# A change to a kernel

A Trainium2 kernel in raw Bass. Each change is traced through the code before it is run; then its result is given, and at the end why.

## The inputs

From the reference program:

~~~python
kernel_name = 'mk_xattn_seq_d2_seqx_r4_5fe2f9'
~~~

The reference program's inputs, by name, type and shape:

~~~text
x: float32 [32, 256, 256]
ctx_1024: float32 [32, 120, 256]
L0_xattn_Wq: float32 [256, 256]
L0_xattn_bq: float32 [256]
L0_xattn_Wk: float32 [256, 256]
L0_xattn_bk: float32 [256]
L0_xattn_Wv: float32 [256, 256]
L0_xattn_bv: float32 [256]
L0_xattn_Wo: float32 [256, 256]
L0_xattn_bo: float32 [256]
L0_xattn_W1: float32 [256, 1024]
L0_xattn_b1: float32 [1024]
L0_xattn_W2: float32 [1024, 256]
L0_xattn_b2: float32 [256]
L0_xattn_ln_q_g: float32 [256]
L0_xattn_ln_q_b: float32 [256]
L0_xattn_ln_ff_g: float32 [256]
L0_xattn_ln_ff_b: float32 [256]
L1_xattn_gamma: float32 [256]
L1_xattn_beta: float32 [256]
~~~

## The kernel

This version passes the check below. Parts that the changes do not touch are left out, as marked.

~~~python
from collections import namedtuple
from contextlib import ExitStack
import concourse.bass as bass
from concourse import mybir
F32 = mybir.dt.float32
F32R = mybir.dt.float32r
ALU = mybir.AluOpType
ACT = mybir.ActivationFunctionType
AX = mybir.AxisListType
Batch = namedtuple("Batch", "half slot")
def number(b):
    return 2 * b.half + b.slot
def done(b, per=1, k=None):
    return per * number(b) + (per if k is None else k)
def wait(eng, sem, count):
    if not isinstance(count, int) or count > 0:
        eng.wait_ge(sem, count)
def build(nc, x, ctx, Wq, bq, Wk, bk, Wv, bv, Wo, bo, W1, b1, W2, b2,
          ln_q_g, ln_q_b, ln_ff_g, ln_ff_b, gamma, beta, out):
    P = 128
    B, LQ, D = x.shape
    LK = ctx.shape[1]
    FF = W1.shape[1]
    H = 16
    DH = D // H
    QT = LQ // P
    KD = D // P
    PAIRS = H // 2
    NU = FF // (2 * P)
    BANK = 512
    VW = 32
    KVW = D + 2
    PARTS = 3
    LN_EPS = 1e-5
    Z_EPS = 1e-6
    SCALE = float(DH) ** -0.5
    assert QT == 2 and KD == 2 and B % 2 == 0 and B >= 10 and QT * D == BANK and SCALE == 0.25
    es = ExitStack()
    with es:
        def sb(name, shape, dt=F32):
            return es.enter_context(nc.sbuf_tensor(name, shape, dt))
        def sem(name):
            return es.enter_context(nc.semaphore(name))
# ... lines 44 to 60 left out
        cs = sb("cs", [LK, 2, D])
# ... lines 62 to 66 left out
        xn = sb("xn", [P, QT, D])
        xT_hi, xT_lo = sb("xT_hi", [P, KD, LQ], F32R), sb("xT_lo", [P, KD, LQ], F32R)
        cT_hi, cT_lo = sb("cT_hi", [P, KD, LK], F32R), sb("cT_lo", [P, KD, LK], F32R)
        q_hi, q_lo = sb("q_hi", [P, KD, LQ], F32R), sb("q_lo", [P, KD, LQ], F32R)
        k_rows = sb("k_rows", [LK, D])
        k_hi, k_lo = sb("k_hi", [P, KD, LK], F32R), sb("k_lo", [P, KD, LK], F32R)
        q_stack = sb("q_stack", [P, PAIRS, LQ], F32R)
        k_stack = sb("k_stack", [P, 2, PAIRS, LK], F32R)
        v_aug = sb("v_aug", [LK, 2, H, VW])
        neg_max = sb("neg_max", [P, QT, H])
        max_parts = sb("max_parts", [P, QT, 4 * PAIRS], F32R)
        max_T = sb("max_T", [4 * PAIRS, LQ], F32R)
        probs = sb("probs", [LK, H, LQ])
        aug = sb("aug", [P, H // 4, LQ])
        den_inv = sb("den_inv", [P, QT, H])
        cn = sb("cn", [P, QT, D])
        cnT_hi, cnT_lo = sb("cnT_hi", [P, KD, LQ], F32R), sb("cnT_lo", [P, KD, LQ], F32R)
        c_min, c_exp, k_phi = sb("c_min", [LK, D]), sb("c_exp", [LK, D]), sb("k_phi", [LK, D])
        c_hi, c_lo = sb("c_hi", [LK, KVW], F32R), sb("c_lo", [LK, KVW], F32R)
        kp_hi, kp_lo = sb("kp_hi", [LK, D], F32R), sb("kp_lo", [LK, D], F32R)
        kv_hi, kv_lo = sb("kv_hi", [P, 2, KD, KVW], F32R), sb("kv_lo", [P, 2, KD, KVW], F32R)
        x1, hn = sb("x1", [P, QT, D]), sb("hn", [P, QT, D])
        x1_b2 = sb("x1_b2", [P, 2, QT, D])
        hT_hi, hT_lo = sb("hT_hi", [P, KD, LQ], F32R), sb("hT_lo", [P, KD, LQ], F32R)
        th = sb("th", [P, 2, BANK])
        act_f = sb("act_f", [P, NU, BANK])
        a_hi, a_lo = sb("a_hi", [P, NU, BANK], F32R), sb("a_lo", [P, NU, BANK], F32R)
        x2_tiles = sb("x2_tiles", [P, 4, QT, D])
        x2, x2_min, x2_exp, q_phi = (x2_tiles[:, i] for i in range(4))
        qpT_hi, qpT_lo = sb("qpT_hi", [P, KD, LQ], F32R), sb("qpT_lo", [P, KD, LQ], F32R)
        z_den, z_inv = sb("z_den", [P, QT]), sb("z_inv", [P, QT])
        x3_tiles = sb("x3_tiles", [P, 4, QT, D])
        x3, y, yg, y_out = (x3_tiles[:, i] for i in range(4))
        mean_rstd, shift = sb("mean_rstd", [P, 3, QT]), sb("shift", [P, 3, QT])
        wq_raw = hn
        rows = probs[0:1].rearrange("o h q -> o (h q)")[:, 0:4 * D]
        b1_row = probs[0:1].rearrange("o h q -> o (h q)")[:, 4 * D:4 * D + FF]
        bq_row = probs[0:1].rearrange("o h q -> o (h q)")[:, 4 * D + FF:5 * D + FF]
        w1_in = act_f[:].rearrange("p u (i n) -> p (u i n)", i=2).rearrange("p (k n) -> p k n", k=KD)
        w2_in = x2_tiles[:].rearrange("p i t e -> p (i t e)").rearrange("p (c n) -> p c n", n=D)
        wqkvo_in = x3_tiles[:].rearrange("p i t e -> p (i t e)").rearrange("p (i k n) -> p i k n", i=4, k=KD)
        S = es.enter_context(nc.psum_tensor("S", [P, 4, BANK], F32))
        X = es.enter_context(nc.psum_tensor("X", [P, 4, BANK], F32))
        wq_loaded, wkv_loaded, small_loaded, w2_loaded, dense_small_loaded = (
            sem(n) for n in ("wq_loaded", "wkv_loaded", "small_loaded", "w2_loaded", "dense_small_loaded"))
        gain_loaded, wo_w1_loaded = sem("gain_loaded"), sem("wo_w1_loaded")
# ... lines 113 to 115 left out
        bq_ps, b1_ps, rows_ps, w_hid, dense_hid, gain_set, proj_set = (
            sem(n) for n in ("bq_ps", "b1_ps", "rows_ps", "w_hid", "dense_hid", "gain_set", "proj_set"))
        q_tilt_set, ff_tilt_set, q_tilt_spread, wq_set, wq_hid, wq_split, w1_set = (
            sem(n) for n in ("q_tilt_set", "ff_tilt_set", "q_tilt_spread", "wq_set", "wq_hid", "wq_split", "w1_set"))
        dense_spread, dense_set = sem("dense_spread"), sem("dense_set")
        x_loaded = [sem(f"x_loaded{i}") for i in range(2)]
        c_loaded = [sem(f"c_loaded{i}") for i in range(2)]
        q_stacked, k_stacked, max_stacked, stored = (sem(n) for n in ("q_stacked", "k_stacked", "max_stacked", "stored"))
        xT_ps, cT_ps, q_ps, k_ps, kv_rows_ps, kv_ps, s_ps, maxT_ps, st_ps, pv_ps, aug_ps = (
            sem(n) for n in ("xT_ps", "cT_ps", "q_ps", "k_ps", "kv_rows_ps", "kv_ps", "s_ps", "maxT_ps", "st_ps", "pv_ps",
                             "aug_ps"))
        cnT_ps, wo_ps, hT_ps, f1_ps, f2_ps, qpT_ps, la_ps = (
            sem(n) for n in ("cnT_ps", "wo_ps", "hT_ps", "f1_ps", "f2_ps", "qpT_ps", "la_ps"))
        xT_hid, cT_hid, q_hid, k_hid, k_copied, v_copied, c_exped, kv_hid, probs_set, aug_set = (
            sem(n) for n in ("xT_hid", "cT_hid", "q_hid", "k_hid", "k_copied", "v_copied", "c_exped", "kv_hid", "probs_set",
                             "aug_set"))
        cnT_hid, hT_hid, th_set, a_hid, x2_exped, qpT_hid = (
            sem(n) for n in ("cnT_hid", "hT_hid", "th_set", "a_hid", "x2_exped", "qpT_hid"))
        stat1, mv1, xn_set, xT_split, cT_split, q_split, k_split, k_phi_set, kp_hid, kp_split, kv_split = (
            sem(n) for n in ("stat1", "mv1", "xn_set", "xT_split", "cT_split", "q_split", "k_split", "k_phi_set", "kp_hid",
                             "kp_split", "kv_split"))
        max_set, max_hid, max_split, maxT_set, den_set, cn_set, cnT_split = (
            sem(n) for n in ("max_set", "max_hid", "max_split", "maxT_set", "den_set", "cn_set", "cnT_split"))
        x1_set, stat2, mv2, hn_set, hT_split, act_set, x2_set, q_phi_set, qpT_split, z_set, z_inved, x3_set, stat3, mv3 = (
            sem(n) for n in ("x1_set", "stat2", "mv2", "hn_set", "hT_split", "act_set", "x2_set", "q_phi_set", "qpT_split",
                             "z_set", "z_inved", "x3_set", "stat3", "mv3"))
        c_mined, c_hid, c_split, x_bo_set, var1, rstd1, var2, rstd2, x1_b2_set, a_split, x2_mined, var3, rstd3 = (
            sem(n) for n in ("c_mined", "c_hid", "c_split", "x_bo_set", "var1", "rstd1", "var2", "rstd2", "x1_b2_set",
                             "a_split", "x2_mined", "var3", "rstd3"))
# ... lines 145 to 147 left out
        SMALL_COUNT, DENSE_SMALL_COUNT, FIXED_COUNT = 16 * 3, 16 * 8, 4
        block = es.enter_context(nc.Block())
        def periods(eng, period, set_up_projections=None):
            def line(n):
                return [Batch(m // 2, m % 2) if 0 <= m < B else None for m in (n + 1, n, n - 1, n - 2, n - 3, n - 4)]
            for n in range(-1, 6):
                period(eng, *line(n))
                if n == -1 and set_up_projections is not None:
                    set_up_projections()
            with eng.Fori(0, B // 2 - 4) as j:
                period(eng, Batch(j + 3, 1), Batch(j + 3, 0), Batch(j + 2, 1), Batch(j + 2, 0), Batch(j + 1, 1), Batch(j + 1, 0))
                period(eng, Batch(j + 4, 0), Batch(j + 3, 1), Batch(j + 3, 0), Batch(j + 2, 1), Batch(j + 2, 0), Batch(j + 1, 1))
            for n in range(B - 2, B + 4):
                period(eng, *line(n))
        raw, permuted = "p (g j r) -> p g r j", "p (g r j) -> p g r j"
        def chunks(w, order):
            return [w[:, k, 0:D].rearrange(order, g=KD, r=2 * DH) for k in range(KD)]
        def settled(eng):
            eng.sem_inc(passed)
        def is_first(b):
            return isinstance(b.half, int) and b == Batch(0, 0)
        @block.sync
        def _(sp):
            def load_x(b):
                for sem_ in (x_bo_set, xn_set):
                    wait(sp, sem_, number(b) - 1)
                sp.dma_start(xs[:, b.slot], x[bass.ds(number(b), 1)].rearrange("b (t p) d -> p (b t) d", p=P)
                             ).then_inc(x_loaded[b.slot], 16)
            def load_c(b):
                for sem_ in (cT_ps, k_phi_set, c_split):
                    wait(sp, sem_, number(b) - 1)
                sp.dma_start(cs[:, b.slot], ctx[bass.ds(number(b), 1)].rearrange("b k d -> k (b d)")
                             ).then_inc(c_loaded[b.slot], 16)
            def load_weight(dst, w, sem_):
                sp.dma_start(dst, w.rearrange("(k p) n -> p k n", p=P)).then_inc(sem_, 16)
            def load_columns(i, v, sem_):
                sp.dma_start(cols[:, i], v.rearrange("(k p) -> p k", p=P), allow_slow_non_contiguous=True).then_inc(sem_, 16)
            load_weight(wqkvo_in[:, 0], Wq, wq_loaded)
            load_x(Batch(0, 0))
# ... lines 187 to 190 left out
            load_weight(wqkvo_in[:, 2], Wv, wkv_loaded)
            sp.dma_start(bq_row, bq.rearrange("(a d) -> a d", a=1)).then_inc(small_loaded, 16)
            for g in range(KD):
                sp.dma_start(cols[:, 1, g:g + 1], bk[g * P:(g + 1) * P].rearrange("(j r o) -> r j o", r=2 * DH, o=1),
                             allow_slow_non_contiguous=True).then_inc(small_loaded, 16)
            load_x(Batch(0, 1))
            load_c(Batch(0, 1))
            load_weight(wqkvo_in[:, 3], Wo, wo_w1_loaded)
            load_weight(w1_in, W1, wo_w1_loaded)
            for i, v in ((2, bv), (5, ln_ff_g), (6, ln_ff_b)):
                load_columns(i, v, dense_small_loaded)
            sp.dma_start(b1_row, b1.rearrange("(a d) -> a d", a=1)).then_inc(dense_small_loaded, 16)
            for i, v in enumerate((bo, b2, gamma, beta)):
                sp.dma_start(rows[:, i * D:(i + 1) * D], v.rearrange("(a d) -> a d", a=1)).then_inc(dense_small_loaded, 16)
            load_weight(w2_in, W2, w2_loaded)
            def store(d):
                sp.wait_ge(y_out_set, done(d))
                sp.dma_start(out[bass.ds(number(d), 1)].rearrange("b (t p) d -> p (b t) d", p=P), y_out
                             ).then_inc(stored, 16)
            def period(sp, g, f, a, b, d, e):
                new = g is not None and not (isinstance(g.half, int) and g.half == 0)
                if a is not None:
                    sp.wait_ge(maxT_set, done(a))
                    sp.dma_start(q_stack[96:100].bitcast(F32), max_T[:].bitcast(F32)).then_inc(max_stacked, 16)
                if new:
                    load_x(g)
                    load_c(g)
                if f is not None:
                    if is_first(f):
                        sp.wait_ge(k_fixed, 3)
                    if a is not None:
                        sp.wait_ge(st_ps, done(a, PAIRS))
                        settled(sp)
                    sp.wait_ge(k_split, done(f))
                    settled(sp)
                    for part, src in enumerate((k_hi, k_lo, k_hi)):
                        for ab in range(2):
                            r = 32 * part + DH * ab
                            sp.dma_start(k_stack[r:r + DH, ab].bitcast(F32), src[64 * ab:64 * ab + 64].bitcast(F32)
                                         ).then_inc(k_stacked, 16)
                    sp.wait_ge(q_split, done(f))
                    for part, src in enumerate((q_hi, q_hi, q_lo)):
                        sp.dma_start(q_stack[32 * part:32 * part + 32].bitcast(F32), src[:].bitcast(F32)
                                     ).then_inc(q_stacked, 16)
                if e is not None:
                    store(e)
            periods(sp, period)
            sp.wait_ge(stored, 16 * B)
        K_DMAS, Q_DMAS = PARTS * 2, PARTS
        @block.tensor
        def _(pe):
            def split_mm(out_, stat, mov, n):
                parts = [(c, s, m) for c in range(n) for s, m in ((0, 1), (1, 0), (0, 0))]
                for i, (c, s, m) in enumerate(parts):
                    last = nc.tensor.matmul(out_, stat(c, s), mov(c, m), start=(i == 0), stop=(i == len(parts) - 1))
                return last
            pe.wait_ge(ident_set, 2)
            def query_tilt():
                pe.wait_ge(wq_loaded, 16)
                pe.wait_ge(q_tilt_spread, 1)
                pe.wait_ge(small_loaded, SMALL_COUNT)
                for k in range(KD):
                    nc.tensor.matmul(S[:, 3, 0:D], q_tilt_wide[:, k], wqkvo_in[:, 0, k], start=(k == 0), stop=False)
                nc.tensor.matmul(S[:, 3, 0:D], q_tilt_row[:], bq_row, start=False, stop=True).then_inc(bq_ps, 1)
            def ffn_tilt():
                pe.wait_ge(wo_w1_loaded, 16 * 2)
                pe.wait_ge(dense_small_loaded, DENSE_SMALL_COUNT)
                pe.wait_ge(dense_spread, 1)
                for i in range(2):
                    n = slice(i * BANK, (i + 1) * BANK)
                    for k in range(KD):
                        nc.tensor.matmul(S[:, i], ff_tilt_wide[:, k], w1_in[:, k, n], start=(k == 0), stop=False)
                    last = nc.tensor.matmul(S[:, i], ff_tilt_row[:], b1_row[:, n], start=False, stop=True)
                last.then_inc(b1_ps, 1)
            def spread_rows():
                pe.wait_ge(dense_spread, 1)
                for k in range(KD):
                    nc.tensor.matmul(S[:, 2, 0:D], bv_wide[:, k], wqkvo_in[:, 3, k], start=(k == 0), stop=False)
                nc.tensor.matmul(S[:, 2, 0:D], ones[0:1, 0:P], rows[:, 0:D], start=False, stop=True)
                for i, o in ((1, S[:, 2, D:2 * D]), (2, S[:, 3, 0:D]), (3, S[:, 3, D:2 * D])):
                    last = nc.tensor.matmul(o, ones[0:1, 0:P], rows[:, i * D:(i + 1) * D], start=True, stop=True)
                last.then_inc(rows_ps, 1)
            def rows_to_columns(out_, src):
                for k in range(KD):
                    for t in range(QT):
                        last = nc.tensor.transpose(out_[:, k * LQ + t * P:k * LQ + (t + 1) * P],
                                                   src[:, t, k * P:(k + 1) * P], ident[:])
                return last
            def context_columns(f, a, d, e):
                pe.wait_ge(c_loaded[f.slot], 16 * (f.half + 1))
                if e is not None:
                    pe.wait_ge(x2_set, done(e))
                elif d is not None:
                    pe.wait_ge(x1_set, done(d))
                elif a is not None:
                    pe.wait_ge(cT_split, done(a))
                for k in range(KD):
                    last = nc.tensor.transpose(X[:, 0, k * LK:(k + 1) * LK], cs[:, f.slot, k * P:(k + 1) * P],
                                               ident[0:LK, 0:LK])
                last.then_inc(cT_ps, 1)
            def q_phi_columns(e, a):
                pe.wait_ge(q_phi_set, done(e))
                if a is not None:
                    pe.wait_ge(q_split, done(a))
                rows_to_columns(X[:, 1], q_phi).then_inc(qpT_ps, 1)
            def attention_rows(b):
                pe.wait_ge(aug_set, done(b, 2))
                pe.wait_ge(probs_set, done(b, PAIRS))
                for t in range(QT):
                    for G in range(H // 4):
                        last = nc.tensor.transpose(S[:, t, G * P:(G + 1) * P], aug[:, G, t * P:(t + 1) * P], ident[:])
                last.then_inc(aug_ps, 1)
            def project_kv(f, a, b):
                pe.wait_ge(cT_split, done(f))
                if b is not None:
                    pe.wait_ge(aug_set, done(b, 2))
                elif a is not None:
                    pe.wait_ge(v_copied, done(a))
                split_mm(X[0:LK, 3, 0:2 * D], lambda c, s: (cT_hi, cT_lo)[s][:, c],
                         lambda c, m: (wkv_hi, wkv_lo)[m][:, c], KD).then_inc(kv_rows_ps, 1)
            def linear_attention(e, b):
                pe.wait_ge(qpT_split, done(e))
                pe.wait_ge(kv_split, done(e, KD))
                if b is not None:
                    pe.wait_ge(probs_set, done(b, PAIRS))
                else:
                    pe.wait_ge(x3_set, number(e))
                for t in range(QT):
                    split_mm(S[:, 2 + t, 0:KVW], lambda c, s: (qpT_hi, qpT_lo)[s][:, c, t * P:(t + 1) * P],
                             lambda c, m: (kv_hi, kv_lo)[m][:, e.slot, c], KD).then_inc(la_ps, 1)
            def ffn_up(d, b, f, u, i):
                if u == 0 and i == 0:
# ... lines 323 to 339 left out
            def scores(a, b, e, t, half):
                if t == 0 and half == 0:
                    pe.wait_ge(k_stacked, 16 * K_DMAS * done(a))
                    pe.wait_ge(q_stacked, 16 * Q_DMAS * done(a))
                    if b is not None:
                        pe.wait_ge(cn_set, done(b))
                if t == 0 and half == 1 and e is not None:
                    pe.wait_ge(x3_set, done(e))
                if t > 0:
                    pe.wait_ge(max_set, done(a, 2 * QT, 2 * (t - 1) + half + 1))
                for p in range(half * PAIRS // 2, (half + 1) * PAIRS // 2):
                    last = nc.tensor.matmul(S[:, p // 2, (p % 2) * 2 * LK:(p % 2 + 1) * 2 * LK],
                                            q_stack[0:96, p, t * P:(t + 1) * P],
                                            k_stack[0:96, :, p], start=True, stop=True)
                last.then_inc(s_ps, 1)
            def attention_columns(b, f, d, e):
                pe.wait_ge(cn_set, done(b))
                if f is not None:
                    pe.wait_ge(cT_split, done(f))
                elif e is not None:
                    pe.wait_ge(x2_set, done(e))
                rows_to_columns(X[:, 0], cn).then_inc(cnT_ps, 1)
            def k_columns(f, a, e):
                pe.wait_ge(k_copied, done(f))
                if e is not None:
                    pe.wait_ge(qpT_split, done(e))
                elif a is not None:
                    pe.wait_ge(q_split, done(a))
                for g in range(KD):
                    last = nc.tensor.transpose(X[:, 1, g * LK:(g + 1) * LK], k_rows[:, g * P:(g + 1) * P], ident[0:LK, 0:LK])
                last.then_inc(k_ps, 1)
            def project_o(b):
                pe.wait_ge(cnT_split, done(b))
                for t in range(QT):
                    last = split_mm(X[:, 0, t * D:(t + 1) * D], lambda c, s: (cnT_hi, cnT_lo)[s][:, c, t * P:(t + 1) * P],
                                    lambda c, m: (wo_hi, wo_lo)[m][:, c], KD)
                last.then_inc(wo_ps, 1)
            def max_columns(a):
                pe.wait_ge(max_set, done(a, 2 * QT))
                pe.wait_ge(max_split, done(a))
                for t in range(QT):
                    last = nc.tensor.transpose(S[0:4 * PAIRS, 0, t * P:(t + 1) * P], max_parts[:, t].bitcast(F32), ident[:])
                last.then_inc(maxT_ps, 1)
            def x_columns(f):
                pe.wait_ge(xn_set, done(f))
                pe.wait_ge(k_split, done(f))
                rows_to_columns(X[:, 1], xn).then_inc(xT_ps, 1)
            def project_q(f):
                pe.wait_ge(xT_split, done(f))
                for g in range(KD):
                    last = split_mm(X[:, 1, g * LQ:(g + 1) * LQ],
                                    lambda c, s: (wq_hi, wq_lo)[s][:, c, g * P:(g + 1) * P],
                                    lambda c, m: (xT_hi, xT_lo)[m][:, c], KD)
                last.then_inc(q_ps, 1)
            def hidden_columns(b, a):
                pe.wait_ge(hn_set, done(b))
                if a is not None:
                    pe.wait_ge(max_set, done(a, 2 * QT, 2 * QT - 1))
                rows_to_columns(S[:, 1], hn).then_inc(hT_ps, 1)
            def linear_state(b, d, f):
                pe.wait_ge(kp_split, done(b))
                pe.wait_ge(c_split, done(b))
                if d is not None:
                    pe.wait_ge(act_set, done(d, NU))
                elif f is not None:
                    pe.wait_ge(v_copied, done(f))
                for c in range(KD):
                    split_mm(X[:, 2 + c, 0:KVW], lambda _, s: (kp_hi, kp_lo)[s][:, c * P:(c + 1) * P],
                             lambda _, m: (c_hi, c_lo)[m][:], 1).then_inc(kv_ps, 1)
            def ffn_down(d, b, e, u, t):
                if (u, t) == (0, 0) and b is not None:
                    pe.wait_ge(x1_set, done(b))
                elif (u, t) == (0, 0) and e is not None:
                    pe.wait_ge(x2_set, done(e))
                if t == 0:
                    pe.wait_ge(a_split, done(d, NU, u + 1))
# ... lines 416 to 424 left out
            def scores_T(a, b, p):
                if p == 0:
                    pe.wait_ge(max_stacked, 16 * done(a))
                    pe.wait_ge(maxT_set, done(a))
                    if b is not None:
                        pe.wait_ge(hT_split, done(b))
                if p >= 4:
                    pe.wait_ge(probs_set, done(a, PAIRS, p - 3))
                for ab in range(2):
                    last = nc.tensor.matmul(S[0:LK, p % 4, ab * LQ:(ab + 1) * LQ], k_stack[0:100, ab, p],
                                            q_stack[0:100, p], start=True, stop=True)
                last.then_inc(st_ps, 1)
            def attend(a, b, f, G):
                pe.wait_ge(probs_set, done(a, PAIRS, 2 * G + 2))
                if G == 0:
                    pe.wait_ge(v_copied, done(a))
                    if b is not None:
                        pe.wait_ge(kv_split, done(b, KD))
                    elif f is not None:
                        pe.wait_ge(v_copied, done(f))
                for c in range(4):
                    h = 4 * G + c
                    last = nc.tensor.matmul(X[32 * c:32 * c + VW, 2 + G // 2, (G % 2) * LQ:(G % 2 + 1) * LQ],
                                            v_aug[:, a.slot, h], probs[:, h], start=True, stop=True)
                if G % 2 == 1:
                    last.then_inc(pv_ps, 1)
            def period(pe, g, f, a, b, d, e):
                def up(u, halves=range(2)):
                    if d is not None:
                        for i in halves:
                            ffn_up(d, b, f, u, i)
                def down(u, tiles=range(QT)):
                    if d is not None:
                        for t in tiles:
                            ffn_down(d, b, e, u, t)
# ... lines 460 to 523 left out
        def _(act):
            def columns_hi(dst, bank):
                return nc.scalar.copy(dst[:], X[:, bank].rearrange("p (k q) -> p k q", k=KD))
            def dense_hi():
                act.wait_ge(wo_w1_loaded, 16 * 2)
                act.wait_ge(dense_small_loaded, DENSE_SMALL_COUNT)
                nc.scalar.copy(wo_hi[:], wqkvo_in[:, 3]).then_inc(dense_hid, 1)
                act.wait_ge(w1_set, 1)
                for k in range(KD):
                    nc.scalar.copy(w1_hi[:, k], w1_in[:, k]).then_inc(dense_hid, 1)
                act.wait_ge(w2_loaded, 16)
                nc.scalar.activation(w2_hi[:], w2_in, ACT.Identity, scale=0.5).then_inc(dense_hid, 1)
            def period(act, g, f, a, b, d, e):
                def copy_attention(i):
                    act.wait_ge(pv_ps, done(b, 2, i + 1))
                    nc.scalar.copy(aug[:, 2 * i:2 * i + 2], X[:, 2 + i].rearrange("p (g q) -> p g q", g=2)
                                   ).then_inc(aug_set, 1)
                def hidden_hi(u):
                    if d is not None:
                        act.wait_ge(act_set, done(d, NU, u + 1))
                        if u == 0:
                            wait(act, f2_ps, number(d))
                        nc.scalar.copy(a_hi[:, u], act_f[:, u]).then_inc(a_hid, 1)
                def gate(u):
                    if d is not None:
                        act.wait_ge(f1_ps, done(d, NU, u + 1))
                        wait(act, act_set, NU * number(d) + u - 1)
                        nc.scalar.activation(th[:, u % 2], X[:, 2 + u % 2], ACT.Tanh, scale=0.5).then_inc(th_set, 1)
                def normalise(i, dst, src):
                    for t in range(QT):
                        last = nc.scalar.activation(dst[:, t], src[:, t], ACT.Identity, bias=shift[:, i, t:t + 1],
                                                    scale=rstd[:, i, t:t + 1])
                    return last
                if e is not None:
                    act.wait_ge(x2_mined, done(e))
                    wait(act, q_phi_set, number(e))
                    nc.scalar.activation(x2_exp, x2_min, ACT.Exp).then_inc(x2_exped, 1)
                if b is not None:
                    wait(act, aug_ps, number(b))
                    copy_attention(0)
                    copy_attention(1)
                if f is not None:
                    act.wait_ge(cT_ps, done(f))
                    wait(act, kv_rows_ps, number(f))
                    nc.scalar.copy(cT_hi[:], X[:, 0, 0:KD * LK].rearrange("p (k q) -> p k q", k=KD)).then_inc(cT_hid, 1)
                if e is not None:
                    act.wait_ge(qpT_ps, done(e))
                    wait(act, la_ps, QT * number(e))
                    columns_hi(qpT_hi, 1).then_inc(qpT_hid, 1)
                if f is not None:
                    act.wait_ge(kv_rows_ps, done(f))
                    wait(act, k_ps, number(f))
                    nc.scalar.copy(k_rows[:], X[0:LK, 3, 0:D]).then_inc(k_copied, 1)
                    wait(act, pv_ps, 2 * (number(f) - 1))
                    for g_ in range(KD):
# ... lines 579 to 581 left out
                    last.then_inc(v_copied, 1)
                    act.wait_ge(shift1, done(f))
                    wait(act, xT_ps, number(f))
                    normalise(0, xn, xs[:, f.slot]).then_inc(xn_set, 1)
                if a is not None:
                    act.wait_ge(c_loaded[a.slot], 16 * (a.half + 1))
                    nc.scalar.activation(c_min[:], cs[:, a.slot], ACT.Relu, scale=-1.0).then_inc(c_mined, 1)
                    act.wait_ge(c_mined, done(a))
                    wait(act, k_phi_set, number(a))
                    nc.scalar.activation(c_exp[:], c_min[:], ACT.Exp, scale=-1.0).then_inc(c_exped, 1)
                if b is not None:
                    act.wait_ge(cnT_ps, done(b))
                    wait(act, wo_ps, number(b))
                    columns_hi(cnT_hi, 0).then_inc(cnT_hid, 1)
                gate(0)
                if f is not None:
# ... lines 598 to 626 left out
                if f is not None:
                    act.wait_ge(q_ps, done(f))
                    wait(act, q_stacked, 16 * Q_DMAS * number(f))
                    columns_hi(q_hi, 1).then_inc(q_hid, 1)
                    if is_first(f):
                        dense_hi()
                if b is not None:
                    wait(act, la_ps, QT * (number(b) - 1))
                    for c in range(KD):
                        act.wait_ge(kv_ps, done(b, KD, c + 1))
                        nc.scalar.copy(kv_hi[:, b.slot, c], X[:, 2 + c, 0:KVW]).then_inc(kv_hid, 1)
                if a is not None:
                    if is_first(a):
                        act.wait_ge(rows_ps, 1)
                    wait(act, pv_ps, 2 * number(a))
                    for p in range(PAIRS):
                        act.wait_ge(st_ps, done(a, PAIRS, p + 1))
                        nc.scalar.activation(probs[:, 2 * p:2 * p + 2], S[0:LK, p % 4].rearrange("k (h q) -> k h q", h=2),
                                             ACT.Exp).then_inc(probs_set, 1)
            act.wait_ge(wkv_loaded, 16 * 2)
            for dst, src in zip(chunks(wkv_hi, permuted), chunks(wqkvo_in[:, 1], raw)):
# ... lines 648 to 653 left out
        def _(dve):
            V = nc.vector
# ... lines 656 to 670 left out
            def set_up_projections():
                dve.wait_ge(wkv_loaded, 16 * 2)
                dve.wait_ge(w_hid, 1)
                for dst, src, hi in zip(chunks(wkv_lo, permuted), chunks(wqkvo_in[:, 1], raw), chunks(wkv_hi, permuted)):
                    V.tensor_tensor(dst, src, hi.bitcast(F32), ALU.subtract)
                dve.wait_ge(w_hid, 2)
                V.tensor_tensor(wkv_lo[:, :, D:2 * D], wqkvo_in[:, 2], wkv_hi[:, :, D:2 * D].bitcast(F32),
                                ALU.subtract).then_inc(proj_set, 1)
# ... lines 679 to 692 left out
            def max_row_ones():
                dve.wait_ge(fixed_set, 1)
                V.memset(k_stack[96:98, 0].bitcast(F32), 1.0).then_inc(k_fixed, 1)
                V.memset(k_stack[96:100, 1].bitcast(F32), 1.0).then_inc(k_fixed, 1)
                dve.wait_ge(k_fixed, 2)
                V.memset(k_stack[96:98, 1].bitcast(F32), 0.0).then_inc(k_fixed, 1)
            def spread_dense():
                dve.wait_ge(dense_small_loaded, DENSE_SMALL_COUNT)
                V.tensor_tensor(tilt[:, 1], cols[:, 6], cols[:, 5], ALU.subtract).then_inc(ff_tilt_set, 1)
                for k in range(KD):
                    V.tensor_scalar(bv_wide[:, k], ones[:, 0:P], cols[:, 2, k:k + 1], None, ALU.mult)
                dve.wait_ge(ff_tilt_set, 1)
                for k in range(KD):
                    last = V.tensor_scalar(ff_tilt_wide[:, k], ones[:, 0:P], tilt[:, 1, k:k + 1], 1.0 / D, ALU.mult, ALU.mult)
                last.then_inc(dense_spread, 1)
# ... lines 708 to 722 left out
            def dense_rows():
                dve.wait_ge(rows_ps, 1)
                V.tensor_copy(bo_all[:], S[:, 2, 0:D])
                V.tensor_copy(b2_all[:], S[:, 2, D:2 * D])
                V.tensor_copy(gamma_all[:], S[:, 3, 0:D])
                V.tensor_copy(beta_all[:], S[:, 3, D:2 * D]).then_inc(dense_set, 1)
            def row_stats(i, src, stat_sem):
                for t in range(QT):
                    last = V.bn_stats(stats[:, i, t], src[:, t])
                last.then_inc(stat_sem, 1)
            def mean_variance(i, stat_sem, mv_sem, b):
                dve.wait_ge(stat_sem, done(b))
                settled(dve)
                for t in range(QT):
                    last = V.bn_aggr(mv[:, i, t], stats[:, i, t])
                last.then_inc(mv_sem, 1)
            def lo_part(dst, src, hi):
                return V.tensor_tensor(dst, src, hi.bitcast(F32), ALU.subtract)
            def bank(b):
                return X[:, b].rearrange("p (k q) -> p k q", k=KD)
            def flat(tile):
                return tile.rearrange("p t e -> p (t e)")
            def maxima(a, t, half):
                dve.wait_ge(s_ps, done(a, 2 * QT, 2 * t + half + 1))
                banks = slice(2 * half, 2 * half + 2)
                V.tensor_reduce(neg_max[:, t].rearrange("p (b h) -> p b h", b=4)[:, banks],
                                S[:, banks, 0:4 * LK].rearrange("p b (h k) -> p b h k", h=4),
                                axis=AX.X, op=ALU.max, negate=True).then_inc(max_set, 1)
            def hidden(d, u):
                dve.wait_ge(th_set, done(d, NU, u + 1))
                wait(dve, a_split, NU * number(d))
                V.scalar_tensor_tensor(out=act_f[:, u], in0=th[:, u % 2], scalar=1.0, in1=X[:, 2 + u % 2],
                                       op0=ALU.add, op1=ALU.mult).then_inc(act_set, 1)
            def residual_out(e):
                dve.wait_ge(la_ps, done(e, QT))
                V.tensor_scalar(z_den[:], S[:, 2:4, D], Z_EPS, None, ALU.add).then_inc(z_set, 1)
                dve.wait_ge(z_set, done(e))
                V.reciprocal(z_inv[:], z_den[:]).then_inc(z_inved, 1)
                dve.wait_ge(z_inved, done(e))
                wait(dve, y_set, number(e))
                for t in range(QT):
                    last = V.scalar_tensor_tensor(out=x3[:, t], in0=S[:, 2 + t, 0:D], scalar=z_inv[:, t:t + 1],
                                                  in1=x2[:, t], op0=ALU.mult, op1=ALU.add)
                last.then_inc(x3_set, 1)
# ... lines 767 to 776 left out
                        last = V.tensor_tensor(cn[:, t, g * P:(g + 1) * P].rearrange("p (j a e) -> p j a e", a=2, e=DH),
                                               val, inv[:, :, :, None].to_broadcast([P, H // 4, 2, DH]), ALU.mult)
                last.then_inc(cn_set, 1)
            def elu_x2(e):
                dve.wait_ge(f2_ps, done(e))
                dve.wait_ge(x1_b2_set, done(e))
                V.tensor_tensor(x2, bank(0), x1_b2[:, e.slot], ALU.add).then_inc(x2_set, 1)
                dve.wait_ge(x2_set, done(e))
                wait(dve, x2_exped, number(e))
                V.tensor_scalar(x2_min, x2, 0.0, None, ALU.min).then_inc(x2_mined, 1)
                dve.wait_ge(x2_exped, done(e))
                wait(dve, qpT_ps, number(e))
                V.scalar_tensor_tensor(out=flat(q_phi), in0=flat(x2_exp), scalar=-1.0, in1=flat(x2), op0=ALU.add,
                                       op1=ALU.max).then_inc(q_phi_set, 1)
            def period(dve, g, f, a, b, d, e):
                if e is not None:
                    elu_x2(e)
                if f is not None:
                    dve.wait_ge(cT_hid, done(f))
                    lo_part(cT_lo[:], X[:, 0, 0:KD * LK].rearrange("p (k q) -> p k q", k=KD), cT_hi[:]).then_inc(cT_split, 1)
                    if is_first(f):
                        max_row_ones()
                    if a is not None and is_first(a):
                        dense_rows()
                if e is not None:
                    dve.wait_ge(qpT_hid, done(e))
                    lo_part(qpT_lo[:], bank(1), qpT_hi[:]).then_inc(qpT_split, 1)
                if b is not None:
                    attention_out(b)
                if e is not None:
                    residual_out(e)
                if b is not None:
                    dve.wait_ge(cnT_hid, done(b))
                    lo_part(cnT_lo[:], bank(0), cnT_hi[:]).then_inc(cnT_split, 1)
                if d is not None:
                    hidden(d, 0)
# ... lines 813 to 828 left out
                if b is not None:
# ... lines 830 to 832 left out
                    wait(dve, hn_set, number(b))
                    V.tensor_tensor(x1[:], bank(0), x_bo[:], ALU.add).then_inc(x1_set, 1)
                    dve.wait_ge(x1_set, done(b))
                    row_stats(1, x1, stat2)
# ... lines 837 to 854 left out
                if f is not None:
                    dve.wait_ge(xT_hid, done(f))
                    lo_part(xT_lo[:], bank(1), xT_hi[:]).then_inc(xT_split, 1)
                    if is_first(f):
                        spread_dense()
                if d is not None:
                    hidden(d, 2)
                if a is not None:
                    dve.wait_ge(maxT_ps, done(a))
                    wait(dve, max_stacked, 16 * number(a))
                    V.tensor_copy(max_T[:], S[0:4 * PAIRS, 0, 0:LQ]).then_inc(maxT_set, 1)
                if d is not None:
                    hidden(d, 3)
# ... lines 868 to 870 left out
                if e is not None:
                    dve.wait_ge(x3_set, done(e))
                    wait(dve, mean3, number(e))
                    row_stats(2, x3, stat3)
                if a is not None:
                    dve.wait_ge(c_exped, done(a))
                    wait(dve, kp_split, number(a))
                    V.scalar_tensor_tensor(out=k_phi[:], in0=c_exp[:], scalar=-1.0, in1=cs[:, a.slot], op0=ALU.add,
                                           op1=ALU.max).then_inc(k_phi_set, 1)
                if f is not None:
                    dve.wait_ge(q_hid, done(f))
                    lo_part(q_lo[:], bank(1), q_hi[:]).then_inc(q_split, 1)
                    if is_first(f):
                        dense_lo()
                if b is not None:
                    dve.wait_ge(kv_hid, done(b, KD))
                    for c in range(KD):
                        lo_part(kv_lo[:, b.slot, c], X[:, 2 + c, 0:KVW], kv_hi[:, b.slot, c]).then_inc(kv_split, 1)
                if a is not None:
                    dve.wait_ge(k_phi_set, done(a))
                    wait(dve, kv_ps, KD * number(a))
                    V.tensor_copy(kp_hi[:], k_phi[:]).then_inc(kp_hid, 1)
                if e is not None:
                    mean_variance(2, stat3, mv3, e)
                if g is not None:
                    dve.wait_ge(x_loaded[g.slot], 16 * (g.half + 1))
                    wait(dve, mean1, number(g))
                    row_stats(0, xs[:, g.slot], stat1)
                if a is not None:
                    dve.wait_ge(kp_hid, done(a))
                    lo_part(kp_lo[:], k_phi[:], kp_hi[:]).then_inc(kp_split, 1)
                if g is not None:
                    mean_variance(0, stat1, mv1, g)
            periods(dve, period, set_up_projections)
        @block.gpsimd
        def _(pool):
            G = nc.gpsimd
# ... lines 908 to 919 left out
            def scale_and_shift(i, mv_sem, var_sem, rstd_sem, mean_sem, shift_sem, used, b, centre):
                pool.wait_ge(mv_sem, done(b))
                settled(pool)
                G.tensor_scalar(var_eps[:, i], mv[:, i, :, 1], 1.0, LN_EPS, ALU.mult, ALU.add).then_inc(var_sem, 1)
                pool.wait_ge(var_sem, done(b))
                wait(pool, used, number(b))
                G.tensor_tensor(rstd[:, i], var_eps[:, i], minus_half[:], ALU.pow).then_inc(rstd_sem, 1)
                pool.wait_ge(rstd_sem, done(b))
                G.tensor_tensor(mean_rstd[:, i], mv[:, i, :, 0], rstd[:, i], ALU.mult).then_inc(mean_sem, 1)
                pool.wait_ge(mean_sem, done(b))
                settled(pool)
                G.tensor_scalar(shift[:, i], mean_rstd[:, i], -1.0, centre, ALU.mult, ALU.add).then_inc(shift_sem, 1)
# ... lines 932 to 948 left out
            def period(pool, g, f, a, b, d, e):
                def hidden_lo(u):
                    if d is not None:
                        pool.wait_ge(a_hid, done(d, NU, u + 1))
                        if u == 0:
                            wait(pool, f2_ps, number(d))
                        G.tensor_tensor(a_lo[:, u], act_f[:, u], a_hi[:, u].bitcast(F32), ALU.subtract).then_inc(a_split, 1)
                hidden_lo(0)
                if b is not None:
                    scale_and_shift(1, mv2, var2, rstd2, mean2, shift2, hn_set, b, 1.0)
                hidden_lo(1)
                if a is not None:
                    if is_first(a):
                        pool.wait_ge(dense_set, 1)
                    pool.wait_ge(x_loaded[a.slot], 16 * (a.half + 1))
                    wait(pool, x1_set, number(a))
                    for t in range(QT):
                        last = G.tensor_tensor(x_bo[:, t], xs[:, a.slot, t], bo_all[:], ALU.add)
                    last.then_inc(x_bo_set, 1)
                hidden_lo(2)
                hidden_lo(3)
                if a is not None:
                    pool.wait_ge(c_loaded[a.slot], 16 * (a.half + 1))
                    wait(pool, kv_ps, KD * number(a))
                    settled(pool)
                    G.tensor_scalar(c_hi[:, 0:D], cs[:, a.slot], 1.0, 0.0, ALU.mult, ALU.add).then_inc(c_hid, 1)
                    pool.wait_ge(c_hid, done(a))
                    G.tensor_tensor(c_lo[:, 0:D], cs[:, a.slot], c_hi[:, 0:D].bitcast(F32), ALU.subtract).then_inc(c_split, 1)
                if b is not None:
                    pool.wait_ge(x1_set, done(b))
                    wait(pool, x2_set, number(b) - 1)
                    for t in range(QT):
                        last = G.tensor_tensor(x1_b2[:, b.slot, t], x1[:, t], b2_all[:], ALU.add)
                    last.then_inc(x1_b2_set, 1)
                if g is not None:
                    scale_and_shift(0, mv1, var1, rstd1, mean1, shift1, xn_set, g, 1.0)
                if e is not None:
                    finish(e)
            periods(pool, period)
_INS = ['x', 'ctx_1024', 'L0_xattn_Wq', 'L0_xattn_bq', 'L0_xattn_Wk', 'L0_xattn_bk', 'L0_xattn_Wv', 'L0_xattn_bv',
        'L0_xattn_Wo', 'L0_xattn_bo', 'L0_xattn_W1', 'L0_xattn_b1', 'L0_xattn_W2', 'L0_xattn_b2', 'L0_xattn_ln_q_g',
        'L0_xattn_ln_q_b', 'L0_xattn_ln_ff_g', 'L0_xattn_ln_ff_b', 'L1_xattn_gamma', 'L1_xattn_beta']
def kernel(**inputs):
# ... lines 992 to 997 left out
    for name in _INS:
        a = _np.ascontiguousarray(inputs[name])
        arrays[f"in_{name}_dram"] = a
        args.append(nc.dram_tensor(f"in_{name}_dram", a.shape, _mybir.dt.from_np(a.dtype), kind="ExternalInput").ap())
    args.append(nc.dram_tensor("out_0_dram", inputs["x"].shape, _mybir.dt.float32, kind="ExternalOutput").ap())
# ... lines 1003 to 1006 left out
~~~

## The check

Each version is built for the chip and then run in the instruction-level simulator with its race detector on. The run must end, and the outputs must be finite and agree with the reference within bounds. A version can fail by a data race, a semaphore race, a deadlock, NaN or inf, wrong values, a read of memory that it has not written, or a refusal by the build. The simulator fills memory that was never written with NaN and refuses most reads of bytes that still belong to an earlier tile. The race detector takes semaphore waits and drains, with what follows from them, as order. Queue order serves between TensorE's matmuls and transposes, except in the row-tile case below; on another engine it does not order a compute instruction's write after an earlier compute instruction's read, whatever the distance. It also counts as data races, when nothing orders them, two engines on one PSUM bank and 32-partition quadrant, reads included; two matmuls from different row tiles of one tiling mode into one bank and quadrant; and two Pool instructions in which different Q7 cores both read or both write the same 16 partitions, the cores being counted from each operand's start partition. A wait on an engine's compute instruction covers its earlier compute instructions. Most reads of SBUF or PSUM bytes last written under another tensor's name are refused, padding included.

## Change 1, to the kernel above

~~~diff
--- before.py
+++ after.py
@@ -70,18 +70,19 @@
         q_hi, q_lo = sb("q_hi", [P, KD, LQ], F32R), sb("q_lo", [P, KD, LQ], F32R)
         k_rows = sb("k_rows", [LK, D])
         k_hi, k_lo = sb("k_hi", [P, KD, LK], F32R), sb("k_lo", [P, KD, LK], F32R)
-        q_stack = sb("q_stack", [P, PAIRS, LQ], F32R)
+        q_stack = sb("q_stack", [P, 2, PAIRS, LQ], F32R)
         k_stack = sb("k_stack", [P, 2, PAIRS, LK], F32R)
         v_aug = sb("v_aug", [LK, 2, H, VW])
         neg_max = sb("neg_max", [P, QT, H])
         max_parts = sb("max_parts", [P, QT, 4 * PAIRS], F32R)
         max_T = sb("max_T", [4 * PAIRS, LQ], F32R)
-        probs = sb("probs", [LK, H, LQ])
+        probs_all = sb("probs_all", [P, H, LQ])
+        probs = probs_all[0:LK]
         aug = sb("aug", [P, H // 4, LQ])
         den_inv = sb("den_inv", [P, QT, H])
         cn = sb("cn", [P, QT, D])
         cnT_hi, cnT_lo = sb("cnT_hi", [P, KD, LQ], F32R), sb("cnT_lo", [P, KD, LQ], F32R)
-        c_min, c_exp, k_phi = sb("c_min", [LK, D]), sb("c_exp", [LK, D]), sb("k_phi", [LK, D])
+        k_phi = sb("k_phi", [LK, D])
         c_hi, c_lo = sb("c_hi", [LK, KVW], F32R), sb("c_lo", [LK, KVW], F32R)
         kp_hi, kp_lo = sb("kp_hi", [LK, D], F32R), sb("kp_lo", [LK, D], F32R)
         kv_hi, kv_lo = sb("kv_hi", [P, 2, KD, KVW], F32R), sb("kv_lo", [P, 2, KD, KVW], F32R)
@@ -91,8 +92,7 @@
         th = sb("th", [P, 2, BANK])
         act_f = sb("act_f", [P, NU, BANK])
         a_hi, a_lo = sb("a_hi", [P, NU, BANK], F32R), sb("a_lo", [P, NU, BANK], F32R)
-        x2_tiles = sb("x2_tiles", [P, 4, QT, D])
-        x2, x2_min, x2_exp, q_phi = (x2_tiles[:, i] for i in range(4))
+        x2, q_phi = sb("x2", [P, QT, D]), sb("q_phi", [P, QT, D])
         qpT_hi, qpT_lo = sb("qpT_hi", [P, KD, LQ], F32R), sb("qpT_lo", [P, KD, LQ], F32R)
         z_den, z_inv = sb("z_den", [P, QT]), sb("z_inv", [P, QT])
         x3_tiles = sb("x3_tiles", [P, 4, QT, D])
@@ -101,9 +101,9 @@
         wq_raw = hn
         rows = probs[0:1].rearrange("o h q -> o (h q)")[:, 0:4 * D]
         b1_row = probs[0:1].rearrange("o h q -> o (h q)")[:, 4 * D:4 * D + FF]
-        bq_row = probs[0:1].rearrange("o h q -> o (h q)")[:, 4 * D + FF:5 * D + FF]
+        bq_row = aug[0:1, 0]
         w1_in = act_f[:].rearrange("p u (i n) -> p (u i n)", i=2).rearrange("p (k n) -> p k n", k=KD)
-        w2_in = x2_tiles[:].rearrange("p i t e -> p (i t e)").rearrange("p (c n) -> p c n", n=D)
+        w2_in = probs_all[:, H // 2:H].rearrange("p h q -> p (h q)").rearrange("p (c n) -> p c n", n=D)
         wqkvo_in = x3_tiles[:].rearrange("p i t e -> p (i t e)").rearrange("p (i k n) -> p i k n", i=4, k=KD)
         S = es.enter_context(nc.psum_tensor("S", [P, 4, BANK], F32))
         X = es.enter_context(nc.psum_tensor("X", [P, 4, BANK], F32))
@@ -211,9 +211,18 @@
                 new = g is not None and not (isinstance(g.half, int) and g.half == 0)
                 if a is not None:
                     sp.wait_ge(maxT_set, done(a))
-                    sp.dma_start(q_stack[96:100].bitcast(F32), max_T[:].bitcast(F32)).then_inc(max_stacked, 16)
+                    sp.dma_start(q_stack[96:100, a.slot].bitcast(F32), max_T[:].bitcast(F32)).then_inc(max_stacked, 16)
                 if new:
                     load_x(g)
+                if f is not None:
+                    if b is not None:
+                        sp.wait_ge(st_ps, done(b, PAIRS))
+                        settled(sp)
+                    sp.wait_ge(q_split, done(f))
+                    for part, src in enumerate((q_hi, q_hi, q_lo)):
+                        sp.dma_start(q_stack[32 * part:32 * part + 32, f.slot].bitcast(F32), src[:].bitcast(F32)
+                                     ).then_inc(q_stacked, 16)
+                if new:
                     load_c(g)
                 if f is not None:
                     if is_first(f):
@@ -228,10 +237,6 @@
                             r = 32 * part + DH * ab
                             sp.dma_start(k_stack[r:r + DH, ab].bitcast(F32), src[64 * ab:64 * ab + 64].bitcast(F32)
                                          ).then_inc(k_stacked, 16)
-                    sp.wait_ge(q_split, done(f))
-                    for part, src in enumerate((q_hi, q_hi, q_lo)):
-                        sp.dma_start(q_stack[32 * part:32 * part + 32].bitcast(F32), src[:].bitcast(F32)
-                                     ).then_inc(q_stacked, 16)
                 if e is not None:
                     store(e)
             periods(sp, period)
@@ -349,7 +354,7 @@
                     pe.wait_ge(max_set, done(a, 2 * QT, 2 * (t - 1) + half + 1))
                 for p in range(half * PAIRS // 2, (half + 1) * PAIRS // 2):
                     last = nc.tensor.matmul(S[:, p // 2, (p % 2) * 2 * LK:(p % 2 + 1) * 2 * LK],
-                                            q_stack[0:96, p, t * P:(t + 1) * P],
+                                            q_stack[0:96, a.slot, p, t * P:(t + 1) * P],
                                             k_stack[0:96, :, p], start=True, stop=True)
                 last.then_inc(s_ps, 1)
             def attention_columns(b, f, d, e):
@@ -432,7 +437,7 @@
                     pe.wait_ge(probs_set, done(a, PAIRS, p - 3))
                 for ab in range(2):
                     last = nc.tensor.matmul(S[0:LK, p % 4, ab * LQ:(ab + 1) * LQ], k_stack[0:100, ab, p],
-                                            q_stack[0:100, p], start=True, stop=True)
+                                            q_stack[0:100, a.slot, p], start=True, stop=True)
                 last.then_inc(st_ps, 1)
             def attend(a, b, f, G):
                 pe.wait_ge(probs_set, done(a, PAIRS, 2 * G + 2))
@@ -556,8 +561,7 @@
                     return last
                 if e is not None:
                     act.wait_ge(x2_mined, done(e))
-                    wait(act, q_phi_set, number(e))
-                    nc.scalar.activation(x2_exp, x2_min, ACT.Exp).then_inc(x2_exped, 1)
+                    nc.scalar.activation(q_phi[:], q_phi[:], ACT.Exp).then_inc(x2_exped, 1)
                 if b is not None:
                     wait(act, aug_ps, number(b))
                     copy_attention(0)
@@ -585,10 +589,10 @@
                     normalise(0, xn, xs[:, f.slot]).then_inc(xn_set, 1)
                 if a is not None:
                     act.wait_ge(c_loaded[a.slot], 16 * (a.half + 1))
-                    nc.scalar.activation(c_min[:], cs[:, a.slot], ACT.Relu, scale=-1.0).then_inc(c_mined, 1)
+                    wait(act, kp_split, number(a))
+                    nc.scalar.activation(k_phi[:], cs[:, a.slot], ACT.Relu, scale=-1.0).then_inc(c_mined, 1)
                     act.wait_ge(c_mined, done(a))
-                    wait(act, k_phi_set, number(a))
-                    nc.scalar.activation(c_exp[:], c_min[:], ACT.Exp, scale=-1.0).then_inc(c_exped, 1)
+                    nc.scalar.activation(k_phi[:], k_phi[:], ACT.Exp, scale=-1.0).then_inc(c_exped, 1)
                 if b is not None:
                     act.wait_ge(cnT_ps, done(b))
                     wait(act, wo_ps, number(b))
@@ -637,7 +641,7 @@
                         nc.scalar.copy(kv_hi[:, b.slot, c], X[:, 2 + c, 0:KVW]).then_inc(kv_hid, 1)
                 if a is not None:
                     if is_first(a):
-                        act.wait_ge(rows_ps, 1)
+                        act.wait_ge(dense_set, 1)
                     wait(act, pv_ps, 2 * number(a))
                     for p in range(PAIRS):
                         act.wait_ge(st_ps, done(a, PAIRS, p + 1))
@@ -741,7 +745,7 @@
             def bank(b):
                 return X[:, b].rearrange("p (k q) -> p k q", k=KD)
             def flat(tile):
-                return tile.rearrange("p t e -> p (t e)")
+                return tile[:].rearrange("p t e -> p (t e)")
             def maxima(a, t, half):
                 dve.wait_ge(s_ps, done(a, 2 * QT, 2 * t + half + 1))
                 banks = slice(2 * half, 2 * half + 2)
@@ -780,13 +784,12 @@
             def elu_x2(e):
                 dve.wait_ge(f2_ps, done(e))
                 dve.wait_ge(x1_b2_set, done(e))
-                V.tensor_tensor(x2, bank(0), x1_b2[:, e.slot], ALU.add).then_inc(x2_set, 1)
+                V.tensor_tensor(x2[:], bank(0), x1_b2[:, e.slot], ALU.add).then_inc(x2_set, 1)
                 dve.wait_ge(x2_set, done(e))
-                wait(dve, x2_exped, number(e))
-                V.tensor_scalar(x2_min, x2, 0.0, None, ALU.min).then_inc(x2_mined, 1)
+                wait(dve, qpT_ps, number(e))
+                V.tensor_scalar(q_phi[:], x2[:], 0.0, None, ALU.min).then_inc(x2_mined, 1)
                 dve.wait_ge(x2_exped, done(e))
-                wait(dve, qpT_ps, number(e))
-                V.scalar_tensor_tensor(out=flat(q_phi), in0=flat(x2_exp), scalar=-1.0, in1=flat(x2), op0=ALU.add,
+                V.scalar_tensor_tensor(out=flat(q_phi), in0=flat(q_phi), scalar=-1.0, in1=flat(x2), op0=ALU.add,
                                        op1=ALU.max).then_inc(q_phi_set, 1)
             def period(dve, g, f, a, b, d, e):
                 if e is not None:
@@ -874,8 +877,7 @@
                     row_stats(2, x3, stat3)
                 if a is not None:
                     dve.wait_ge(c_exped, done(a))
-                    wait(dve, kp_split, number(a))
-                    V.scalar_tensor_tensor(out=k_phi[:], in0=c_exp[:], scalar=-1.0, in1=cs[:, a.slot], op0=ALU.add,
+                    V.scalar_tensor_tensor(out=k_phi[:], in0=k_phi[:], scalar=-1.0, in1=cs[:, a.slot], op0=ALU.add,
                                            op1=ALU.max).then_inc(k_phi_set, 1)
                 if f is not None:
                     dve.wait_ge(q_hid, done(f))
~~~

### Trace

1. The hunks, in order.
- `q_stack` gains a slot axis: `[P, 2, PAIRS, LQ]`. `probs` becomes `probs_all[0:LK]`. `c_min` and `c_exp` go.
- `x2_tiles` is replaced by the tensors `x2` and `q_phi`.
- `bq_row` moves to `aug[0:1, 0]`. `w2_in` moves to `probs_all[:, H // 2:H]`.
- SP: the max DMA writes slot `a.slot`. The query DMAs move ahead of `load_c` and the k DMAs, write `f.slot`, and wait on `st_ps` of b.
- TensorE: `scores` and `scores_T` read `a.slot`.
- ScalarE: exp in place on `q_phi` without the `q_phi_set` wait. Relu and exp run on `k_phi` behind `kp_split`. The first probs write waits on `dense_set` instead of `rows_ps`.
- VectorE: `flat` takes `tile[:]`. `elu_x2` works in `q_phi` behind `qpT_ps`. The `k_phi` write is in place and loses its `kp_split` wait.

2. Space. With LQ = 256, `q_stack` grows from 8 KiB to 16 KiB. `x2_tiles` (8 KiB) becomes 4 KiB, and `c_min` plus `c_exp` release 2 KiB. `probs_all` has the same 16 KiB per partition. The net growth is 2 KiB. Adding the printed tensors and the split weights (`wq`, `wkv`, `wo`, `w1`, `w2`, about 48 KiB) gives roughly 197 KiB, against the 208 KiB usable that the Trainium skill's SBUF page gives. Some declarations are left out, so no exact total exists. Nothing printed shows an overflow.

3. Aliases inside `probs_all`. `rows` takes elements 0 to 1023 and `b1_row` 1024 to 2047 (FF = 1024, since `w2_in` holds eight chunks). `w2_in` starts at 8 * 256 = 2048 and ends at 4096. There is no overlap, and the old `bq_row` range, which would have collided, is gone. The view is `[P, 8, 256]`, as before. All of these bytes carry the one name `probs_all`.

4. `bq_row` in `aug`. The row has LQ = 256 = D elements on partition 0, in F32, as the matmul had. It is read in `query_tilt` on TensorE. The first printed overwrite of that row in `aug` is `copy_attention(0)`, behind `act.wait_ge(pv_ps, done(b, 2, i + 1))`. That increment is a much later TensorE instruction, so the tilt read is covered. Each aug half is written on all 128 partitions, so no stale row remains.

5. Can the first probs exp overwrite `w2_in` while it is being read? It is read by ScalarE in `dense_hi` and by VectorE in `dense_lo` (left out), both in the period n = 0. The exps for a = 0 come at n = 1, with p = 4..7 landing on heads 8 to 15. ScalarE now waits on `dense_set`, which VectorE raises in `dense_rows` at n = 1, after everything it issued at n = 0. That covers the `dense_lo` reads. ScalarE's own read needs more than queue order: it ends with the `dense_hid` increment, and `w2_lo` cannot be formed without that result, so the path is `dense_hid`, `dense_lo`, `dense_set`. Its exact wait line is left out. The load itself was met by `act.wait_ge(w2_loaded, 16)`. The dropped `rows_ps` wait survives in `dve.wait_ge(rows_ps, 1)` inside `dense_rows`.

6. Can the `dense_set` wait deadlock? VectorE reaches `dense_rows` after `cT_hid` of f = 1, which ScalarE issues earlier in that period, and after `rows_ps`, which `dense_rows` already needed. ScalarE waits only near the end of the period. Pool also waits on `dense_set`. No cycle appears.

7. `q_phi` in place. VectorE writes the minimum after `wait(dve, qpT_ps, number(e))`, so TensorE's transposes of the previous batch have finished reading. ScalarE's exp follows `x2_mined` of done(e), which carries that order, so the removed `q_phi_set` wait is implied. VectorE's last write follows `x2_exped` of done(e). Its read of `x2` follows the `x2_set` wait. On reuse of `x2`, the residual read is closed by `dve.wait_ge(x3_set, done(e))`. The read in the `q_phi` instruction is closed through `q_phi_set`, `q_phi_columns` and the later `f2_ps`. At e = 0 the `qpT_ps` wait is skipped and nothing earlier used the tensor.

8. `k_phi` in place. For a = 0, `wait(act, kp_split, 0)` is skipped and the buffer is new. For a = 1 the count is 1: `kp_lo` of batch 0 has finished, and the `kp_hi` copy before it on VectorE too. The chain is then relu, wait on `c_mined`, exp, wait on `c_exped`, VectorE's write. VectorE's own earlier read against its new write is ordered by `kp_split` to ScalarE to `c_exped`, so the removed direct wait is still implied. `cs` reuse in `load_c` waits on `k_phi_set`, which follows both ScalarE reads of `cs`.

9. Does the earlier `kp_split` wait close a cycle? In period n with f present, ScalarE has already waited on `shift1` of done(f). That comes from Pool after VectorE's `mean_variance(0, ...)` at the end of n-1, later than `kp_split` there. In the tail, n = B, VectorE's period B-1 needs only ScalarE work of period B-1 or before. The suspicion closes.

10. Query slots. At n = 0, f = 0 writes slot 0, with no b. At n = 1, f = 1 writes slot 1 while a = 0 is read in slot 0. At n = 2, f = 2 writes slot 0 after `st_ps` >= 8, the last `scores_T` of b = 0, so its `scores` reads are also past. In the loop, f = Batch(j+3, 1) and b = Batch(j+2, 1) share slot 1, and the second half pairs slot 0 likewise. The last period with an f, n = B-1, waits on batch B-3 of the same parity. The max rows of slot a.slot were last read by `scores_T` of a-2, before `maxT_ps` of a on TensorE, which `maxT_set` carries.

11. Could q DMAs of two batches be in flight on `q_stacked`? f's DMAs wait on `q_split` of f. It follows ScalarE's `wait(act, q_stacked, 16 * Q_DMAS * number(f))`; at n = 2 that is 96, both earlier batches complete. TensorE's wait for a was passed before `maxT_set` of a, which SP met at the top of the period. No mixed increments can satisfy a count. This also protects `q_hi` and `q_lo` from overwrite.

12. SP's new order. `load_c(g)` and the k DMAs now follow `q_split` of f. `q_split` of f needs `xn_set`, the projections, and VectorE's preceding items; none needs `c_loaded` of g or `k_stacked` of f, which are consumed in period n+1 by `context_columns` and `scores`. `load_x(g)` stays ahead, and VectorE's `x_loaded` wait comes after `q_lo`. The k DMAs keep `st_ps` of done(a) and `k_split`. TensorE's order inside `period` is left out, but its printed functions take no g.

13. DMA shapes. `q_stack[32 * part:32 * part + 32, f.slot]` is `[32, 8, 256]`, against a source of 128 * 2 * 256; both have 65536 elements in the old order. The partition is dim 0 and each row is 2048 contiguous elements. The `k_stack[r:r + DH, ab]` DMAs have the same form, so the slotted destination is of a kind already built.

14. Weighing. No certain or possible fault was found. The riskiest new access is the first exp over `w2_in` in `probs_all`, closed by `act.wait_ge(dense_set, 1)`. Next comes the slot rewrite, closed by `sp.wait_ge(st_ps, done(b, PAIRS))`. Residual doubt lies in the unprinted allocations and `dense_lo`. The forecast is that the version passes.

Verdict before the run: it passes the check (chance of passing: 85 in 100).

### Result

The version passed the check. It also gave the right result on a Trainium2 chip.

## Why change 1 passed

A near version failed with a data race:

~~~text
RaceCondition: Single-core race (core 0)
WRITE(probs_all) without proper synchronization with prior op READ(probs_all) which is PE instruction #5, but this WRITE is only synchronized with PE instructions through #0. The current op is SDMA packets on HWDGE queue of SP (qSPDynamicHW) engines 0,1,2,3,4,5,6,7,8,9,10,11,12,13,14,15 (#22 on engine 0).
Prior Instruction I-411 :  PE Matmult out=[dt.float32@S_set+1536:[[2048, 128], [1, 256]]] in=[dt.float32@probs_all_set+2048:[[4096, 1], [1, 256]], dt.float32@q_tilt_row_set:[[128, 1], [1, 128]]] start_tensor_calc=False stop_tensor_calc=True tile_size=(32, 128) tile_position=(0, 0)  update:S[bq_ps]++1
[cut]
~~~

From that version to this one:

~~~diff
--- before.py
+++ after.py
@@ -102,5 +102,5 @@
         rows = probs[0:1].rearrange("o h q -> o (h q)")[:, 0:4 * D]
         b1_row = probs[0:1].rearrange("o h q -> o (h q)")[:, 4 * D:4 * D + FF]
-        bq_row = probs[0:1].rearrange("o h q -> o (h q)")[:, 4 * D + FF:5 * D + FF]
+        bq_row = aug[0:1, 0]
         w1_in = act_f[:].rearrange("p u (i n) -> p (u i n)", i=2).rearrange("p (k n) -> p k n", k=KD)
         w2_in = probs_all[:, H // 2:H].rearrange("p h q -> p (h q)").rearrange("p (c n) -> p c n", n=D)
~~~

The rule comes from the message: a DMA write must be ordered after an earlier TensorE read of the same bytes.

`load_weight(w2_in, W2, w2_loaded)` has no wait for `bq_ps`. It is safe only if the W2 destination shares no byte with operands that TensorE reads during set-up. `w2_in` is now `probs_all[:, H // 2:H]`, elements 2048 to 4095. `rows` takes 0 to 1023 and `b1_row` takes 1024 to 2047. `bq_row = aug[0:1, 0]` puts the 256 bias elements in another tensor.

The near version kept `bq_row` at `4 * D + FF`, elements 2048 to 2303 on partition 0, inside `w2_in`. The message names the pair's read: the matmul that reads `probs_all_set+2048` with 256 elements and `q_tilt_row`, and increments `bq_ps`. The write is an SP-queue DMA to `probs_all`. It is the W2 load: of the printed loads that SP issues after the bias row, only that one covers elements 2048 to 2303. TensorE reads the bias after `small_loaded`, while SP goes on issuing loads.

In the kernel before the change, W2 landed in `x2_tiles`, so the same bias slice was safe.

In `aug`, the first printed overwrite is `copy_attention(0)`, which waits on `pv_ps` from a much later TensorE matmul.

The trace in hindsight. The forecast was right. Steps 3 and 4 decided it; step 3 even named the old range as one that "would have collided".

False steps:
- Step 2, "roughly 197 KiB": printed tensors plus 48 KiB of weights give about 184 to 190 KiB, for LK 64 to 128.
- Step 8, "both ScalarE reads of `cs`": only the Relu reads it.
- Step 10 puts `f = Batch(j+3, 1)` first and calls slot 0 "the second half": the first loop period has f = `Batch(j + 3, 0)`, slot 0, and the second has slot 1.
- Step 12, "its printed functions take no g": `period(pe, g, ...)` does, though the helpers do not.

Steps 2, 5 and 12 leaned on left-out lines. The pass settles the doubts about allocation and `dense_lo`.

To carry over. When a weight's staging area moves into a tensor that already holds small set-up rows, write down each element range, and check that no load without a wait lands on a row that TensorE may still be reading.
